# Ordering of the second layer norm's centring step for the last batch on the Vector engine

A Trainium2 kernel in raw Bass, reviewed for correctness before it was run.

## The reference

~~~python
import numpy as np
import jax
import jax.numpy as jnp
def _softmax(x, axis=-1):
    return jax.nn.softmax(x, axis=axis)
def _gelu(x):
    return jax.nn.gelu(x, approximate=True)
def _silu(x):
    return jax.nn.silu(x)
def _sigmoid(x):
    return jax.nn.sigmoid(x)
def _layernorm(x, axis=-1, eps=1e-05):
    m = jnp.mean(x, axis=axis, keepdims=True)
    v = jnp.var(x, axis=axis, keepdims=True)
    return (x - m) / jnp.sqrt(v + eps)
def _scatter_add(tgt, idx, src, axis=0):
    return tgt.at[idx].add(src)
def _segment_sum(src, seg, n):
    return jax.ops.segment_sum(src, seg, n)
kernel_name = 'mk_adaln_d1_jaxref_r8_41a9a2'
def setup_inputs(seed: int=0):
    np.random.seed(seed)
    _w = jnp.asarray
    def _L0_attn_setup():
        import jax, jax.numpy as jnp
        import numpy as np
        NUM_HEADS = 16
        key = jax.random.key(seed)
        k1, k2, k3 = jax.random.split(key, 3)
        B, S, H = (2, 256, 256)
        x = jax.random.normal(k1, (B, S, H), dtype=jnp.float32)
        lim_qkv = (6.0 / (H + 3 * H)) ** 0.5
        lim_out = (6.0 / (H + H)) ** 0.5
        Wqkv = jax.random.uniform(k2, (3 * H, H), jnp.float32, -lim_qkv, lim_qkv)
        bqkv = jnp.zeros((3 * H,), jnp.float32)
        Wout = jax.random.uniform(k3, (H, H), jnp.float32, -lim_out, lim_out)
        bout = jnp.zeros((H,), jnp.float32)
        return {'x': x, 'Wqkv': Wqkv, 'bqkv': bqkv, 'Wout': Wout, 'bout': bout}
    _L0_attn_in = _L0_attn_setup()
    def _L0_ffn_setup():
        import jax, jax.numpy as jnp
        import numpy as np
        E, H, I = (8, 256, 512)
        TOP_K = 1
        B, S = (1, 256)
        key = jax.random.key(seed)
        ks = jax.random.split(key, 7)
        std = 0.02
        return {'hidden_states': jax.random.normal(ks[0], (B, S, H), dtype=jnp.float32), 'router_w': jax.random.normal(ks[1], (E, H), dtype=jnp.float32) * std, 'gate_up_proj': jax.random.normal(ks[2], (E, H, 2 * I), dtype=jnp.float32) * std, 'down_proj': jax.random.normal(ks[3], (E, I, H), dtype=jnp.float32) * std, 'shared_gate_w': jax.random.normal(ks[4], (H, I), dtype=jnp.float32) * std, 'shared_up_w': jax.random.normal(ks[5], (H, I), dtype=jnp.float32) * std, 'shared_down_w': jax.random.normal(ks[6], (I, H), dtype=jnp.float32) * std}
    _L0_ffn_in = _L0_ffn_setup()
    _L0_c = _w((lambda *s: np.random.randn(*s).astype(np.float32) * 0.05)(4, 256))
    _L0_wmod = _w((lambda *s: np.random.randn(*s).astype(np.float32) * 0.05)(256, 6 * 256) * 256 ** (-0.5))
    _d = {'L0_attn_x': _L0_attn_in['x'], 'L0_attn_Wqkv': _L0_attn_in['Wqkv'], 'L0_attn_bqkv': _L0_attn_in['bqkv'], 'L0_attn_Wout': _L0_attn_in['Wout'], 'L0_attn_bout': _L0_attn_in['bout'], 'L0_ffn_router_w': _L0_ffn_in['router_w'], 'L0_ffn_gate_up_proj': _L0_ffn_in['gate_up_proj'], 'L0_ffn_down_proj': _L0_ffn_in['down_proj'], 'L0_ffn_shared_gate_w': _L0_ffn_in['shared_gate_w'], 'L0_ffn_shared_up_w': _L0_ffn_in['shared_up_w'], 'L0_ffn_shared_down_w': _L0_ffn_in['shared_down_w'], 'L0_c': _L0_c, 'L0_wmod': _L0_wmod}
    _x0 = _d['L0_attn_x']
    _d['L0_attn_x'] = jax.random.normal(jax.random.fold_in(jax.random.key(seed), 1), (4, 512, 256), dtype=_x0.dtype)
    del _x0
    return _d
def reference(L0_attn_x, L0_attn_Wqkv, L0_attn_bqkv, L0_attn_Wout, L0_attn_bout, L0_ffn_router_w, L0_ffn_gate_up_proj, L0_ffn_down_proj, L0_ffn_shared_gate_w, L0_ffn_shared_up_w, L0_ffn_shared_down_w, L0_c, L0_wmod):
    def _L0_attn_ref(x, Wqkv, bqkv, Wout, bout):
        import jax, jax.numpy as jnp
        import numpy as np
        NUM_HEADS = 16
        B, S, H = x.shape
        nh = NUM_HEADS
        hd = H // nh
        qkv = jnp.einsum('bsh,oh->bso', x, Wqkv) + bqkv
        q, k, v = jnp.split(qkv, 3, axis=-1)
        q = q.reshape(B, S, nh, hd).transpose(0, 2, 1, 3)
        k = k.reshape(B, S, nh, hd).transpose(0, 2, 1, 3)
        v = v.reshape(B, S, nh, hd).transpose(0, 2, 1, 3)
        scale = hd ** (-0.5)
        scores = jnp.einsum('bhqd,bhkd->bhqk', q, k) * scale
        causal = jnp.triu(jnp.ones((S, S), dtype=bool), k=1)
        scores = jnp.where(causal, -jnp.inf, scores)
        attn = jax.nn.softmax(scores, axis=-1)
        out = jnp.einsum('bhqk,bhkd->bhqd', attn, v)
        out = out.transpose(0, 2, 1, 3).reshape(B, S, H)
        return jnp.einsum('bsh,oh->bso', out, Wout) + bout
    def _L0_ffn_ref(hidden_states, router_w, gate_up_proj, down_proj, shared_gate_w, shared_up_w, shared_down_w):
        import jax, jax.numpy as jnp
        import numpy as np
        E, H, I = (8, 256, 512)
        TOP_K = 1
        B, S = (1, 256)
        orig_shape = hidden_states.shape
        x = hidden_states.reshape(-1, H)
        T = x.shape[0]
        logits = x @ router_w.T
        top_vals, top_idx = jax.lax.top_k(logits, TOP_K)
        scores = jnp.full_like(logits, -jnp.inf)
        scores = scores.at[jnp.arange(T)[:, None], top_idx].set(top_vals)
        scores = jax.nn.sigmoid(scores.astype(jnp.float32)).astype(logits.dtype)
        xr = x[None, :, :] * scores.T[:, :, None]
        gate_up = jnp.einsum('eth,ehf->etf', xr, gate_up_proj)
        gate, up = jnp.split(gate_up, 2, axis=-1)
        routed = jnp.einsum('etf,efh->eth', up * jax.nn.silu(gate), down_proj)
        routed_sum = routed.sum(axis=0)
        shared = jax.nn.silu(x @ shared_gate_w) * (x @ shared_up_w) @ shared_down_w
        return (shared + routed_sum).reshape(orig_shape)
    x = L0_attn_x
    mod = (_silu(L0_c) @ L0_wmod).reshape(L0_c.shape[0], 6, 1, -1)
    sa, ca, ga, sb, cb, gb = (mod[:, 0], mod[:, 1], mod[:, 2], mod[:, 3], mod[:, 4], mod[:, 5])
    ga = (2 * (ga >= 0) - 1) * jnp.maximum(jnp.abs(ga), 0.25)
    gb = (2 * (gb >= 0) - 1) * jnp.maximum(jnp.abs(gb), 0.25)
    h = _layernorm(x, axis=-1) * (1 + ca) + sa
    x = x + ga * _L0_attn_ref(h, L0_attn_Wqkv, L0_attn_bqkv, L0_attn_Wout, L0_attn_bout)
    h = _layernorm(x, axis=-1) * (1 + cb) + sb
    x = x + gb * _L0_ffn_ref(h, L0_ffn_router_w, L0_ffn_gate_up_proj, L0_ffn_down_proj, L0_ffn_shared_gate_w, L0_ffn_shared_up_w, L0_ffn_shared_down_w)
    return x
_drawn_inputs = setup_inputs
def setup_inputs(seed=0):
    import zlib
    import numpy as np
    out = dict(_drawn_inputs(seed))
    spreads = {'L0_attn_bqkv': (0.0, 0.309), 'L0_attn_bout': (0.0, 0.332)}
    factors = {'L0_ffn_router_w': 8.0,
     'L0_ffn_gate_up_proj': 8.0,
     'L0_ffn_down_proj': 8.0,
     'L0_ffn_shared_gate_w': 8.0,
     'L0_ffn_shared_up_w': 8.0,
     'L0_ffn_shared_down_w': 8.0}
    for name, (base, spread) in spreads.items():
        noise = np.random.default_rng([zlib.crc32(name.encode()), seed]).standard_normal(out[name].shape)
        drawn = base * np.exp(spread * noise) if base else spread * noise
        out[name] = jnp.asarray(drawn.astype(out[name].dtype))
    for name, factor in factors.items():
        out[name] = (out[name] * factor).astype(out[name].dtype)
    return out
~~~

## The kernel before

This version failed with a data race:

~~~text
RaceCondition: Single-core race (core 0)
READ(mv2) without proper synchronization with prior op WRITE(mv2) which is DVE instruction #437, but this READ is only synchronized with DVE instructions through #436.
Prior Instruction I-2833 : DVE BNStatsAggregate wait:S[s_dv]>=55 out=[dt.float32@mv2_set+24:[[32, 128], [1, 2]]] in=[dt.float32@st2_set+72:[[96, 128], [1, 6]]] 
Current Instruction I-2845 : DVE TensorScalarPtr out=[dt.float32@rowg_set+2048:[[4096, 128], [1, 256]]] in=[dt.float32@x_sb_set+3072:[[4096, 128], [1, 256]], dt.float32@mv2_set+24:[[32, 128], [1, 1]], dt.float32@W_set+26272:[[32768, 128], [1, 256]]] op0=AluOpType.subtract reverse0=False op1=AluOpType.mult reverse1=False apply_transpose=False is_tensor_scalar_addr=False is_scalar_tensor_tensor=True is_tensor_tensor_scan=False negate_second_output=False  update:S[s_hm]++1
~~~

Parts that the change does not touch are left out, as marked.

~~~python
import numpy as np
import concourse.bass as bass
from concourse import mybir
from contextlib import ExitStack
F32, F16, BF16, I32 = mybir.dt.float32, mybir.dt.float16, mybir.dt.bfloat16, mybir.dt.int32
U32 = mybir.dt.uint32
ALU = mybir.AluOpType
ACT = mybir.ActivationFunctionType
AX = mybir.AxisListType
P = 128
B, S, H = 4, 512, 256
NH, HD = 16, 16
E, I = 8, 512
TT = S // P
NT = B * TT
KC = H // P
FC = I // P
RT = NT + E - 1
WS = 64.0
EPS = 1e-5
WE = KC * 2 * I + FC * H
WX = 2 * WE
OOB = 1 << 20
NEG = -1e30
UNITS = 11
BU = 4 * UNITS
CUM = [4, 8, 10, 11]
STEP = 1024
RG = 8
YR = 4
NEAR = 3
GAP = 10240
DEEP = 1
DIRECT = 9
BOUNCED = 3 * (E + 1) - DIRECT
POOL_LOW = (0, 1, 2, 4, 6, 9, 10, 12, 14, 15, 17)
NG = 4
# ... lines 38 to 45 left out
SIDE = [(1, "max", 0, 1), (4, "v", 1, 0), (5, "stats1", 2, 0), (6, "v", 1, 1),
# ... lines 47 to 53 left out
LAST = [(3, "up", 0, 0), (7, "hidden", 0, 0), (8, "up", 0, 1), (12, "hidden", 0, 1), (13, "up", 0, 2),
        (17, "hidden", 0, 2), (18, "up", 0, 3), (24, "hidden", 0, 3), (28, "down", 0, 0),
        (31, "down", 0, 1)]
SPLITS = {-1: {20: 0, 30: 1, 36: 2},
# ... lines 58 to 68 left out
def build(nc, x, wqkvT, bqkv, bqkc, woutT, bout, rwT, gup, down, sgw, suw, sdw, cT, wmod, out):
    ctx = ExitStack()
    with ctx:
        def sb(name, shape, dt=F32):
            return ctx.enter_context(nc.sbuf_tensor(name, shape, dt))
        def sem(name):
            return ctx.enter_context(nc.semaphore(name))
        qk_d = nc.dram_tensor("qk_d", [2, 2, NH, 3, HD, S], F16).ap()
        ng_d = nc.dram_tensor("ng_d", [2, 2, 2, 32, P], F16).ap()
        mod_d = nc.dram_tensor("mod_d", [B, 4 * H], F32).ap()
        w_d = nc.dram_tensor("w_d", [BOUNCED, P, 2, STEP], F16).ap()
        h2_d = nc.dram_tensor("h2_d", [B * S, 2 * H], F32).ap()
        W = sb("W", [P, (E + 1) * WX + GAP], F16)
# ... lines 82 to 184 left out
        PT = [probs[:, pt_at[j]:pt_at[j] + 4 * (S - P * j)].rearrange("p (i n) -> p i n", i=4)
# ... lines 186 to 200 left out
        bank = [ctx.enter_context(nc.psum_tensor(f"bank{i}", [P, 512], F32)) for i in range(8)]
        S0, S1, T0, T1, T2, OTb, M0, M1 = bank
        SB = [S0, S1, T2]
# ... lines 204 to 257 left out
        s_x2 = sem("s_x2")
        s_mv2 = sem("s_mv2")
        s_rstd2 = sem("s_rstd2")
        s_hm = sem("s_hm")
# ... lines 262 to 317 left out
        QU, KU = query_units(), key_units()
# ... lines 319 to 348 left out
        NU = len(unit_list)
# ... lines 350 to 503 left out
        def _(po):
# ... lines 505 to 612 left out
            for b in range(-1, B):
                for n in range(BU):
# ... lines 615 to 620 left out
                    for job, c, k in side_jobs(b, n):
# ... lines 622 to 627 left out
                        elif job == "stats2":
                            rstd(ve2, mv2, rs2, c, s_mv2, s_rstd2)
                        elif job == "scale2":
                            modulate2(c, k)
# ... lines 632 to 636 left out
            for t in range(TT):
                rows(B - 2, t)
            rstd(ve2, mv2, rs2, B - 1, s_mv2, s_rstd2)
            def gather(r):
                if r >= RG:
# ... lines 642 to 663 left out
        def _(ac):
# ... lines 665 to 757 left out
                    ac.wait_ge(s_y, TT * (n // FC))
                a.activation(hT[:, 0, n % FC], hid[:, n % 2], ACT.Copy).then_inc(s_hh, 1)
            h_parts(0, 0)
            h_parts(0, 1)
            for u in range(4):
                qk_parts(0, u)
            ac.wait_ge(s_mp, 1)
            ac.wait_ge(s_wl, 1)
            for c, bk in enumerate((T0, T1)):
                a.activation(mraw[:, 512 * c:512 * (c + 1)], bk[0:B, :], ACT.Copy).then_inc(s_mr, 1)
            other_high()
            for b in range(-1, B):
                for n in range(BU):
                    G = NG * b + n // UNITS
                    if b >= 0:
                        exps(BU * b + n)
                    if n % UNITS == 4 and G > 0:
                        outs(G - 1)
                    for job, c, k in side_jobs(b, n):
                        if job == "turn":
                            h_parts(c, k)
                        elif job == "qk":
                            qk_parts(c, k)
                        elif job == "attn":
                            attn_high(c, k)
                        elif job == "h2":
                            h2_high(c, k)
                        elif job == "expo":
                            expo(c)
                        elif job == "up":
                            silu(FC * c + k)
                        elif job == "hidden":
                            hidden_high(FC * c + k)
                    if n in SPLITS[b]:
                        split_high(SPLITS[b][n])
            outs(NG * B - 1)
            expo(B - 2)
            silu(4)
            attn_high(B - 1, 0)
            attn_high(B - 1, 1)
            hidden_high(4)
            for n in range(5, 8):
                silu(n)
                hidden_high(n)
            silu(8)
            h2_high(B - 1, 0)
            h2_high(B - 1, 1)
            silu(9)
            ac.wait_ge(s_top, B)
            a.activation(srow[:, TT * (B - 1):NT], top[:, TT * (B - 1):NT], ACT.Sigmoid).then_inc(s_sg, 1)
            ac.wait_ge(s_sg, 1)
            rows(B - 1)
            hidden_high(8)
            for n in range(10, 14):
                silu(n)
                hidden_high(n - 1)
            hidden_high(12)
            hidden_high(13)
            for n in (14, 15):
                silu(n)
                hidden_high(n)
            def routed_high(r):
                ac.wait_ge(s_rht, r + 1)
                if r >= 2:
                    ac.wait_ge(s_ry, r - 1)
                a.activation(rhT[:, r % 2, 0].rearrange("p f n -> p (f n)"), T1[:, :],
                             ACT.Copy).then_inc(s_rhh, 1)
            def rows_in_high(r):
                ac.wait_ge(s_rxt, r + 1)
                if r >= 2:
                    ac.wait_ge(s_ru, r - 1)
                a.activation(xT[r % 2][:, 0:H], T0[:, 0:H], ACT.Copy).then_inc(s_rxh, 1)
            rows_in_high(0)
            for r in range(RT + 1):
                if r:
                    routed_high(r - 1)
                if r < RT:
                    ac.wait_ge(s_rg, r + 1)
                    if r >= 2:
                        ac.wait_ge(s_rhid, r - 1)
                    a.activation(g32[:, r % 2], [S0, M0][r % 2][:, :], ACT.Silu, scale=1.0 / WS).then_inc(s_rsilu, 1)
                if r + 1 < RT:
                    rows_in_high(r + 1)
        @block.vector
        def _(ve):
            v = nc.vector
            n_dv = [0]
            def link(ins):
                n_dv[0] += 1
                ins.then_inc(s_dv, 1)
                ve.wait_ge(s_dv, n_dv[0])
            def stats1(b):
                ve.wait_ge(s_x[b], 16)
                for t in range(TT):
                    i = v.bn_stats(st1[:, TT * b + t], x_sb[:, TT * b + t])
                link(i)
                for t in range(TT):
                    i = v.bn_aggr(mv1[:, TT * b + t], st1[:, TT * b + t])
                i.then_inc(s_mv, 1)
            def norm1(b):
                ve.wait_ge(s_rstd, b + 1)
                ve.wait_ge(s_mv, b + 1)
                if b:
                    ve.wait_ge(s_xt, KC * b)
                for t in range(TT):
                    n = TT * b + t
                    v.tensor_scalar(xn[:, t], x_sb[:, n], mv1[:, n, 0:1], rs1[:, n:n + 1],
                                    ALU.subtract, ALU.mult).then_inc(s_xn, 1)
            def v_out(b, k):
                ve.wait_ge(s_qkv, 6 * b + 5 + k)
                if k == 0 and b == 0:
                    ve.wait_ge(s_const, 3)
                if k == 0 and b >= 2:
                    ve.wait_ge(s_pv, 16 * (b - 1))
                for t in (2 * k, 2 * k + 1):
                    dst = v1[b % 2][:, NH * 17 * t:NH * 17 * (t + 1)].rearrange("p (h d) -> p h d", d=17)
                    src = M1[:, H * (t % 2):H * (t % 2 + 1)].rearrange("p (h d) -> p h d", d=HD)
                    v.scalar_tensor_tensor(dst[:, :, 0:HD], src, 1.0 / WS,
                                           bvb.rearrange("p (h d) -> p h d", d=HD),
                                           ALU.mult, ALU.add).then_inc(s_v, 1)
            def modulation_columns():
                ve.wait_ge(s_mc, 1)
                ve.wait_ge(s_bias, 48)
                v.tensor_copy(sac[:, :, :], T2[:, 0:8].rearrange("p (k b) -> p k b", k=KC))
                v.tensor_scalar(cac[:, :, :], T2[:, 8:16].rearrange("p (k b) -> p k b", k=KC),
                                1.0, None, ALU.add)
                v.tensor_scalar(bqk[:, 0:2], bqk[:, 0:2], 0.25, None, ALU.mult).then_inc(s_col, 1)
            def low_qkv():
                ve.wait_ge(s_wh, 1)
                v.scalar_tensor_tensor(wq16[:, 1], wq_s, WS, wq16[:, 0], ALU.mult,
                                       ALU.subtract).then_inc(s_wl, 1)
            def low_others():
                ve.wait_ge(s_wh, 3)
                v.scalar_tensor_tensor(wo16[:, 1], wo_s, WS, wo16[:, 0], ALU.mult, ALU.subtract)
                v.scalar_tensor_tensor(rw16[:, 1], rw_s[:, :, :], WS, rw16[:, 0], ALU.mult,
                                       ALU.subtract).then_inc(s_wl, 1)
            def maxima(N):
                b, gr = N // BU, N % BU // UNITS
                t, i, m = QU[N % UNITS]
                w = P * (t + 1)
                par, hp0 = group_heads(gr)
                ve.wait_ge(s_s1, N + 1)
                if N % BU == 0 and b >= 2:
                    ve.wait_ge(s_mt, 2 * (b - 1))
                v.tensor_reduce(mx_v[:, b % 2, hp0 // 4, par, i:i + m, t],
                                SB[N % 3][:, 0:m * w].rearrange("p (i n) -> p i n", i=m),
                                AX.X, ALU.max).then_inc(s_mx, 1)
            def negate(b, f):
                ve.wait_ge(s_mt, 2 * b + f + 1)
                if b or f:
                    ve.wait_ge(s_ngw, 16 * (2 * b + f))
                link(v.tensor_scalar(negm[:, 0], M1[0:32, 0:P], -1.0, None, ALU.mult))
                v.scalar_tensor_tensor(negm[:, 1], M1[0:32, 0:P], -1.0, negm[:, 0], ALU.mult,
                                       ALU.subtract).then_inc(s_neg, 1)
            def normalise(G):
                b, gr = G // NG, G % NG
                ve.wait_ge(s_rt, G + 1)
                if b and gr == 0:
                    ve.wait_ge(s_at, KC * b)
                src = M0[:, :].rearrange("p (t i d) -> p t i d", t=TT, i=4)
                r = rec[:, G % 2, :].rearrange("p (t i) -> p t i", t=TT)
                link(v.reciprocal(r, src[:, :, :, HD]))
                par, hp0 = group_heads(gr)
                dst = an.rearrange("p t (h two d) -> p two t h d", two=2, d=HD)[:, par, :, hp0:hp0 + 4]
                v.tensor_tensor(dst, src[:, :, :, 0:HD], r.unsqueeze(3).to_broadcast([P, TT, 4, HD]),
                                ALU.mult).then_inc(s_nrm, 1)
            def attn_low(b, k):
                ve.wait_ge(s_ath, KC * b + k + 1)
                if b and k == 0:
                    ve.wait_ge(s_o, TT * b)
                v.tensor_tensor(aT[:, 1, k], side_bank("attn", b, k)[:, :], aT[:, 0, k],
                                ALU.subtract).then_inc(s_atl, 1)
            def residual(b, k):
                for t in (2 * k, 2 * k + 1):
                    n = TT * b + t
                    if t % 2 == 0:
                        ve.wait_ge(s_o, n + 2)
                    if t == 0:
                        ve.wait_ge(s_xb, b + 1)
                        if b:
                            ve.wait_ge(s_ht, 2 * b)
                            ve.wait_ge(s_rows, TT * b)
                    link(v.scalar_tensor_tensor(o1[:, t], side_bank("out", b, k)[:, H * (t % 2):H * (t % 2 + 1)],
                                                1.0 / WS, bc[:, b % 2, 0:H], ALU.mult, ALU.mult))
                    v.tensor_tensor(x_sb[:, n], x_sb[:, n], o1[:, t], ALU.add).then_inc(s_x2, 1)
            def stats2(b):
                ve.wait_ge(s_x2, TT * (b + 1))
                for t in range(TT):
                    i = v.bn_stats(st2[:, TT * b + t], x_sb[:, TT * b + t])
                link(i)
                for t in range(TT):
                    i = v.bn_aggr(mv2[:, TT * b + t], st2[:, TT * b + t])
                i.then_inc(s_mv2, 1)
            def scale2(b, t):
                n = TT * b + t
                ve.wait_ge(s_mv2, b + 1)
                ve.wait_ge(s_rstd2, b + 1)
                v.tensor_scalar(h2f[:, t], x_sb[:, n], mv2[:, n, 0:1], rs2[:, n:n + 1],
                                ALU.subtract, ALU.mult).then_inc(s_hm, 1)
            def centre2(b):
                for t in range(TT):
                    n = TT * b + t
                    v.scalar_tensor_tensor(h2f[:, t], x_sb[:, n], mv2[:, n, 0:1], bc[:, b % 2, 2 * H:3 * H],
                                           ALU.subtract, ALU.mult).then_inc(s_hm, 1)
            def modulate2(b):
                ve.wait_ge(s_hm, TT * (b + 1))
                ve.wait_ge(s_rstd2, b + 1)
                for t in range(TT):
                    n = TT * b + t
                    v.scalar_tensor_tensor(h2f[:, t], h2f[:, t], rs2[:, n:n + 1], bc[:, b % 2, H:2 * H],
                                           ALU.mult, ALU.add).then_inc(s_h2v, 1)
            def h2_low(b, k):
                ve.wait_ge(s_hta, 2 * b + k + 1)
                v.tensor_tensor(h2T[:, 1, k, S * b:S * (b + 1)], side_bank("h2", b, k)[:, :],
                                h2T[:, 0, k, S * b:S * (b + 1)], ALU.subtract).then_inc(s_htd, 1)
            def logits(b):
                ve.wait_ge(s_r, b + 1)
                v.tensor_scalar(lg[:, TT * b:TT * (b + 1), :],
                                side_bank("route", b, 0)[:, 0:TT * E].rearrange("p (t e) -> p t e", t=TT),
                                1.0 / WS, None, ALU.mult).then_inc(s_lg, 1)
                ve.wait_ge(s_lg, b + 1)
                v.tensor_reduce(top[:, TT * b:TT * (b + 1)], lg[:, TT * b:TT * (b + 1), :], AX.X,
                                ALU.max).then_inc(s_top, 1)
            def score(b):
                ve.wait_ge(s_expo, b + 1)
                c = slice(TT * b, TT * (b + 1))
                link(v.tensor_scalar(ex[:, c], ex[:, c], 1.0, None, ALU.add))
                v.reciprocal(srow[:, c], ex[:, c]).then_inc(s_srow, 1)
            def split_low(k):
                if k in POOL_LOW:
                    return
                ve.wait_ge(s_eh, k + 1)
                v.scalar_tensor_tensor(split_part(k, 1), staged(k), WS, split_part(k, 0), ALU.mult,
                                       ALU.subtract).then_inc(s_el, 1)
            def hidden(n):
                ve.wait_ge(s_silu, n + 1)
                ve.wait_ge(s_u, n + 1)
                if n >= 2:
                    ve.wait_ge(s_hh, n - 1)
                    ve.wait_ge(s_hl, n - 1)
                scale = 1.0 / WS
                if n < FC * DEEP:
                    scale = 0.5 / WS ** 2
                    link(v.scalar_tensor_tensor(g32[:, n % 2], g32[:, n % 2], 1.0, up_banks(n)[0][:, :],
                                                ALU.add, ALU.mult))
                v.scalar_tensor_tensor(hid[:, n % 2], up_banks(n)[1][:, :], scale, g32[:, n % 2],
                                       ALU.mult, ALU.mult).then_inc(s_hid, 1)
            def hidden_low(n):
                ve.wait_ge(s_hh, n + 1)
                ve.wait_ge(s_hid, n + 1)
                if n >= FC and n % FC == 0:
                    ve.wait_ge(s_y, TT * (n // FC))
                v.tensor_tensor(hT[:, 1, n % FC], hid[:, n % 2], hT[:, 0, n % FC], ALU.subtract).then_inc(s_hl, 1)
            def add_shared(n):
                ve.wait_ge(s_ye, n + 1)
                v.tensor_tensor(x_sb[:, n], x_sb[:, n], yo[:, n % 2], ALU.add).then_inc(s_x3, 1)
            def shared_out(b, half):
                for t in (2 * half, 2 * half + 1):
                    n = TT * b + t
                    if b < DEEP:
                        y = M1[:, H * (t % 2):H * (t % 2 + 1)]
                        ve.wait_ge(s_y, TT * b + 2 * half + 2)
                    else:
                        y = [T2, OTb][half][:, H * (t % 2):H * (t % 2 + 1)]
                        ve.wait_ge(s_y, TT * b + 2 * half + 2)
                    if n == 0:
                        ve.wait_ge(s_gbb, 16)
                    if n >= 2:
                        ve.wait_ge(s_x3, n - 1)
                    v.scalar_tensor_tensor(yo[:, n % 2], y, 1.0 / WS, gbb[:, b],
                                           ALU.mult, ALU.mult).then_inc(s_ye, 1)
                for t in (2 * half, 2 * half + 1):
                    add_shared(TT * b + t)
            stats1(0)
            norm1(0)
            modulation_columns()
            low_qkv()
            v.memset(qs[0].rearrange("p h two n -> p (h two n)").bitcast(F32), 0.0)
            for r in range(2):
                for p0 in (32, 96):
                    i = v.memset(ks[r][p0:p0 + 32], 1.0)
                i.then_inc(s_zero, 1)
            for b in range(-1, B):
                for n in range(BU):
                    G = NG * b + n // UNITS
                    if b + 1 < B:
                        maxima(BU * (b + 1) + n)
                    if n % UNITS == 7 and G > 0:
                        normalise(G - 1)
                    if b < 0 and n == 22:
                        low_others()
                    for job, c, k in side_jobs(b, n):
                        if job == "max":
                            negate(c, k)
                        elif job == "v":
                            v_out(c, k)
                        elif job == "stats1":
                            stats1(c)
                        elif job == "norm1":
                            norm1(c)
                        elif job == "attn":
                            attn_low(c, k)
                        elif job == "out":
                            residual(c, k)
                        elif job == "stats2":
                            stats2(c)
                        elif job == "scale2":
                            scale2(c, k)
                        elif job == "h2":
                            h2_low(c, k)
                        elif job == "score":
                            score(c)
                        elif job == "route":
                            logits(c)
                        elif job == "up":
                            hidden(FC * c + k)
                        elif job == "hidden":
                            hidden_low(FC * c + k)
                        elif job == "down":
                            shared_out(c, k)
                    if n in SPLITS[b]:
                        split_low(SPLITS[b][n])
            normalise(NG * B - 1)
            score(B - 2)
            def route():
                ve.wait_ge(s_top, B)
                ve.wait_ge(s_const, 5)
                link(v.tensor_tensor(oh[:, :, :], lg[:, :, :], top[:, :].unsqueeze(2).to_broadcast([P, NT, E]),
                                     ALU.is_equal))
                link(v.tensor_tensor(ohw[:, :, :], oh[:, :, :], iw[:, :].unsqueeze(1).to_broadcast([P, NT, E]),
                                     ALU.mult))
                link(v.tensor_reduce(wtop[:, :], ohw[:, :, :], AX.X, ALU.max))
                link(v.tensor_tensor(oh[:, :, :], ohw[:, :, :], wtop[:, :].unsqueeze(2).to_broadcast([P, NT, E]),
                                     ALU.is_equal))
                v.tensor_copy(oh16[:, :, :], oh[:, :, :]).then_inc(s_oh, 1)
            def slots():
                ve.wait_ge(s_rank, 1)
                count = T1[:, NT * E:NT * E + E]
                rank = T1[:, 0:NT * E].rearrange("p (t e) -> p t e", t=NT)
                link(v.tensor_tensor(cmpc[:, :, :], count.unsqueeze(2).to_broadcast([P, E, NT]),
                                     ij[:, :].unsqueeze(1).to_broadcast([P, E, NT]), ALU.is_gt))
                link(v.tensor_reduce(ntile[:, :], cmpc[:, :, :], AX.X, ALU.add))
                link(v.tensor_tensor_scan(ends[:, :], onesE[:, :], ntile[:, :], 0.0, ALU.mult, ALU.add))
                link(v.tensor_tensor(base[:, :], ends[:, :], ntile[:, :], ALU.subtract))
                link(v.tensor_scalar(base[:, :], base[:, :], float(P), None, ALU.mult))
                link(v.tensor_tensor(posf[:, :, :], rank, base[:, :].unsqueeze(1).to_broadcast([P, NT, E]),
                                     ALU.add))
                link(v.tensor_tensor(posf[:, :, :], posf[:, :, :], oh[:, :, :], ALU.mult))
                link(v.tensor_reduce(posr[:, :], posf[:, :, :], AX.X, ALU.add))
            def one_hots():
                link(v.tensor_copy(pos_i[:, :], posr[:, :]))
                link(v.tensor_scalar(pos_i[:, :], pos_i[:, :], ~(P - 1), None, ALU.bitwise_and))
                link(v.tensor_copy(poshi[:, :], pos_i[:, :]))
                link(v.tensor_tensor(poslo[:, :], posr[:, :], poshi[:, :], ALU.subtract))
                link(v.tensor_tensor(ohh[:, :, :], itp[:, :].unsqueeze(1).to_broadcast([P, NT, RT]),
                                     poshi[:, :].unsqueeze(2).to_broadcast([P, NT, RT]), ALU.is_equal))
                v.tensor_tensor(ohv[:, :, :], ohh[:, :, :], idp[:, :].unsqueeze(2).to_broadcast([P, NT, RT]),
                                ALU.mult).then_inc(s_pos, 1)
                for c in range(0, NT, 4):
                    v.tensor_tensor(ohl[:, c:c + 4], il[:, :].unsqueeze(1).to_broadcast([P, 4, P]),
                                    poslo[:, c:c + 4].unsqueeze(2).to_broadcast([P, 4, P]),
                                    ALU.is_equal).then_inc(s_ohl, 1)
            def experts():
                link(v.tensor_tensor(tec[:, :, :], it[:, :].unsqueeze(2).to_broadcast([P, RT, E]),
                                     ends[:, :].unsqueeze(1).to_broadcast([P, RT, E]), ALU.is_ge))
                link(v.tensor_reduce(tef[:, :], tec[:, :, :], AX.X, ALU.add))
                link(v.tensor_scalar(teg[:, :], tef[:, :], E - NEAR + 0.5, float(GAP), ALU.is_lt, ALU.mult))
                link(v.tensor_scalar(tef[:, :], tef[:, :], -float(WX), float(E * WX), ALU.mult, ALU.add))
                v.tensor_tensor(te_i[:, :], tef[:, :], teg[:, :], ALU.add).then_inc(s_te, 1)
            def places():
                ve.wait_ge(s_inv, 1)
                inv = T1[:, H:H + RT]
                v.tensor_scalar(gidx[:, :], inv, -1.0, 0.0, ALU.add, ALU.max).then_inc(s_gi, 1)
                link(v.tensor_scalar(pad[:, :], inv, 0.5, float(OOB), ALU.is_lt, ALU.mult))
                v.scalar_tensor_tensor(sidx[:, :], inv, -1.0, pad[:, :], ALU.add, ALU.add).then_inc(s_si, 1)
            hidden(4)
            attn_low(B - 1, 0)
            attn_low(B - 1, 1)
            hidden_low(4)
            hidden(5)
            residual(B - 1, 0)
            residual(B - 1, 1)
            stats2(B - 1)
            hidden(6)
            hidden_low(5)
            centre2(B - 1)
            hidden(7)
            modulate2(B - 1)
            hidden_low(6)
            hidden_low(7)
            hidden(8)
            h2_low(B - 1, 0)
            h2_low(B - 1, 1)
            hidden(9)
            logits(B - 1)
            route()
            shared_out(1, 0)
            hidden_low(8)
            slots()
            hidden_low(9)
            hidden(10)
# ... lines 1159 to 1206 left out
        def _(pe):
# ... lines 1208 to 1394 left out
            for b in range(-1, B):
                for n in range(BU):
                    G = NG * b + n // UNITS
# ... lines 1398 to 1540 left out
_INS = ["x", "wqkvT", "bqkv", "bqkc", "woutT", "bout", "rwT", "gup", "down", "sgw", "suw", "sdw", "cT", "wmod"]
def kernel(L0_attn_x, L0_attn_Wqkv, L0_attn_bqkv, L0_attn_Wout, L0_attn_bout, L0_ffn_router_w,
# ... lines 1543 to 1554 left out
    for name in _INS:
        a = np.ascontiguousarray(given[name])
        arrays["in_" + name] = a
        args.append(nc.dram_tensor("in_" + name, a.shape, mybir.dt.from_np(a.dtype), kind="ExternalInput").ap())
    args.append(nc.dram_tensor("out_0", (B, S, H), F32, kind="ExternalOutput").ap())
# ... lines 1560 to 1563 left out
~~~

## The change

The last batch's second layer norm is split so that the Vector engine need not sit idle while Pool computes the reciprocal deviation. `centre2` forms (x − mean) times the modulation scale, and `modulate2` later multiplies by `rs2` and adds the shift. The change makes `centre2` wait on `s_mv2`, the semaphore that `stats2` raises after its last `bn_aggr`. The means are then known to be written before they are read as per-partition scalars.

~~~diff
--- before.py
+++ after.py
@@ -954,8 +954,9 @@
                 ve.wait_ge(s_rstd2, b + 1)
                 v.tensor_scalar(h2f[:, t], x_sb[:, n], mv2[:, n, 0:1], rs2[:, n:n + 1],
                                 ALU.subtract, ALU.mult).then_inc(s_hm, 1)
             def centre2(b):
+                ve.wait_ge(s_mv2, b + 1)
                 for t in range(TT):
                     n = TT * b + t
                     v.scalar_tensor_tensor(h2f[:, t], x_sb[:, n], mv2[:, n, 0:1], bc[:, b % 2, 2 * H:3 * H],
                                            ALU.subtract, ALU.mult).then_inc(s_hm, 1)
~~~

## The check

The check is the build for the chip, then a run in the instruction-level simulator with its race detector on. The run must end, and the outputs must be finite and agree with the reference within bounds. The ways it can end:

A. it passes
B. a data race: two accesses to the same memory (SBUF, PSUM or DRAM) that nothing orders, a PSUM bank conflict among them
C. a semaphore race: a wait that different increments can meet, or an increment or clear that is not ordered with a wait and can change what the wait sees
D. deadlock or hang: instructions wait on each other for ever, whether the build finds the cycle, the simulator stops, or the run times out
E. NaN or inf turns up in an output or on the way
F. wrong values: finite, but they differ from the reference by more than the check allows
G. a read of memory that was never written or still holds another tile's data, or an access out of bounds
H. the build refuses the kernel: no space, an operand or instruction that the hardware rules do not allow, or a check of the builder such as low-precision accumulation
I. the chip stops the program with an error

## The review, before the run

**The reported race.** `stats2(B - 1)` writes `mv2[:, 12..15]` with four `bn_aggr` instructions. Only the last carries `i.then_inc(s_mv2, 1)`. `centre2` reads `mv2[:, n, 0:1]` on the same engine. The Trainium skill's VectorE page says the pipeline drain does not make a same-engine read after write safe, and that a semaphore does. The old path had no such wait. The intervening `hidden(6)` and `hidden_low(5)` wait on other semaphores, and the last `link` in `stats2` covers only `bn_stats`. That matches the report, which shows synchronisation through #436 and the write at #437.

**Count on `s_mv2`.** `stats2` runs once per batch, three times in the loop and once in the tail, so the semaphore ends at 4. `centre2(3)` waits for `b + 1` = 4. Only the tail's `stats2` can supply that fourth increment. It sits on the last of four in-order `bn_aggr`, so all four means are covered. `scale2` already uses the same wait.

**Deadlock.** The fourth increment comes earlier in the same Vector program and depends on nothing after it. Pool's `rstd(ve2, mv2, rs2, B - 1, s_mv2, s_rstd2)` also needs only the statistics. `modulate2` then waits for `s_rstd2` = 4. Before that `rstd`, Pool runs `rows(B - 2, t)`. The `score(B - 2)` that these rows should need comes before the Vector tail. No cycle is visible.

**Other operands of `centre2`.**
- `x_sb`: `residual` raises `s_x2`, and `stats2` waits for `TT * (b + 1)` = 16. Safe.
- `h2f` as output: its earlier readers are covered by `residual`'s waits `s_ht >= 2 * b` = 6 and `s_rows >= TT * b` = 12. The trace places `h2f` inside `rowg`. If `o1` shares those bytes, its reads are behind the `s_x2` wait.
- `bc`: the trace shows it inside `W`, at float 26272. `residual` waits for `s_xb >= b + 1` before reading `bc[:, b % 2, 0:H]`. That covers columns 2H:3H only if the whole row is ready when `s_xb` rises. The code that fills it is not shown.

**`modulate2`.** It waits for `s_hm >= TT * (b + 1)` = 16. `scale2` gives 12 over three batches and `centre2` gives 4, so all centring writes are complete. `rs2` is ordered by `s_rstd2`. The in-place update is elementwise.

**`s_h2v`.** The Vector engine raises it four times for the last batch. `residual(3)` waits for six `s_ht` increments, which should come from transposes that consumed Pool's earlier output. Pool's earlier output would then be ordered before these four.

**Reuse of `bc` bytes.** Float 26272 is half-word 52544. With `WX` = 6144 and `GAP` = 10240, expert 2 occupies half-words 47104 to 53248. The weight reload there must follow the last read of `bc`. A wait on the final `s_h2v` would cover both `centre2` and `modulate2`, since they complete in order. That reload is not shown, and the old run stopped before reaching it.

**Rest of the Vector tail.** In `route`, `slots`, `one_hots`, `experts` and `places`, each dependent step is behind a `link` or a named semaphore. `hidden(9)` needs `s_hh` and `s_hl` at 8, and both come from steps for n = 7 that precede it. Scalar issues `silu(8)` before `h2_high` and `silu(9)` before its wait on `s_top`, so the two programs agree.

**Numerics.** (x − m)·(1 + cb)·rstd + sb is the reference formula reassociated in float32. It requires `bc[:, :, 2H:3H]` to hold 1 + cb already, which is not visible. Both tensor inputs of the new operation are float32 in SBUF and start at partition 0.

**Least trusted place.** The bytes of `bc` inside `W`: who completes columns 2H:3H, and what holds back expert 2's reload. The added wait closes the reported fault, and every visible neighbour is ordered.

Chances: A 0.68, B 0.15, C 0.03, D 0.04, E 0.01, F 0.06, G 0.01, H 0.01, I 0.01.

Forecast: A

## The result

The version failed with a data race.

~~~text
RaceCondition: Single-core race (core 0)
WRITE(W) without proper synchronization with prior op WRITE(W) which is Activation instruction #336, but this WRITE is only synchronized with Activation instructions through #334.
Prior Instruction I-1751 : ACT Activation wait:S[s_y]>=12 out=[dt.float16@W_set+22528:[[65536, 128], [1, 512]]] in=[dt.float32@W_set+10240:[[32768, 128], [1, 512]], 0, 1, 0] func=ActivationFunctionType.Copy  update:S[s_hh]++1
Current Instruction I-1754 : ACT Activation wait:S[s_y]>=12 out=[dt.float16@W_set+22528:[[65536, 128], [1, 512]]] in=[dt.float32@W_set+10240:[[32768, 128], [1, 512]], 0, 1, 0] func=ActivationFunctionType.Copy  update:S[s_hh]++1
~~~

## The repair

A later version passed the same check. Against the failing version:

~~~diff
--- before.py
+++ after.py
@@ -805,19 +805,18 @@
             silu(9)
             ac.wait_ge(s_top, B)
             a.activation(srow[:, TT * (B - 1):NT], top[:, TT * (B - 1):NT], ACT.Sigmoid).then_inc(s_sg, 1)
             ac.wait_ge(s_sg, 1)
             rows(B - 1)
             hidden_high(8)
             for n in range(10, 14):
                 silu(n)
                 hidden_high(n - 1)
-            hidden_high(12)
             hidden_high(13)
             for n in (14, 15):
                 silu(n)
                 hidden_high(n)
             def routed_high(r):
                 ac.wait_ge(s_rht, r + 1)
                 if r >= 2:
                     ac.wait_ge(s_ry, r - 1)
                 a.activation(rhT[:, r % 2, 0].rearrange("p f n -> p (f n)"), T1[:, :],
~~~

## Why

The fault is in the Scalar engine's tail, where `hidden_high(12)` is called twice. The loop is

`for n in range(10, 14):`
`    silu(n)`
`    hidden_high(n - 1)`

Its last trip, n = 13, issues `hidden_high(12)`. The next lines are `hidden_high(12)` and `hidden_high(13)`. The tail's printed calls are therefore 4, 5, 6, 7, 8, 9, 10, 11, 12, 12, 13, 14, 15. With 0 to 3, which `LAST` lists, that makes seventeen copies for sixteen chunks.

The message identifies the chunk. Where `n >= FC and n % FC == 0`, `hidden_high(n)` waits with `ac.wait_ge(s_y, TT * (n // FC))`, and it writes `hT[:, 0, n % FC]`. A wait value of 12 with TT = 4 and FC = 4 means n is 12. Both printed instructions carry that wait, so they have the same n. Only 12 is called twice. Both printed instructions have the same destination, the same source (`hid[:, 0]`), the same wait and the same increment of `s_hh`.

Nothing orders the second copy after the first. A normal reuse of a slot comes four chunks later, behind a higher value of `s_y`. The duplicate waits for 12 again, which the first copy already needed. The first copy's `s_hh` increment is not shown to be waited for by the second. The detector therefore knows Scalar only through #334, while the prior write is #336.

The extra increment also shifts the count. `hidden_low(n)` waits for `s_hh >= n + 1`. After the first copy of chunk 12 the count is 13, and the duplicate makes it 14. `hidden_low(13)` waits for 14, so the duplicate can satisfy it before `hidden_high(13)` has written `hT[:, 0, 1]`. It would then subtract the high half of chunk 9. In the same way `hidden_low(14)` can be released by `hidden_high(13)`, and `hidden_low(15)` by `hidden_high(14)`. No run above shows this effect (not run).

The duplicate was already in the earlier version, and the change to `centre2` did not cause it. The earlier run stopped first, at the unordered read of `mv2`. This run got past that point. The Scalar tail reaches chunk 12 only after `ac.wait_ge(s_top, B)`, and the fourth `s_top` comes from `logits(B - 1)`, which follows `centre2(B - 1)` on the Vector engine. The added `s_mv2` wait did its work and uncovered the next fault.

The repair deletes the stray `hidden_high(12)` and nothing else. This is a cure: the second write is gone, and the increments of `s_hh` match the chunk numbers again. A version with that one deletion passed the check.

The evidence does not settle which wait gives synchronisation through #334, because the opening lines of `hidden_high` are left out. The call of `hidden_low(13)` and any waits of the Tensor engine on `s_hh` are left out too.

## On a chip

The double write alone probably stores the same bytes: the PSUM page of the Trainium skill gives ScalarE a strict FIFO queue, and `hidden(14)`, which next overwrites `hid[:, 0]`, waits for a `silu` issued after the duplicate. The extra `s_hh` increment could do real harm, since `hidden_low(13)` could subtract a stale high half and give wrong values. This rests on the code and that page, and was not run.

## The review in hindsight

The review was right that the added wait is correctly counted and closes the `mv2` race. It missed the fault in the Scalar tail. Besides the count of `s_hh` for `hidden(9)`, its one step there was "Scalar issues `silu(8)` before `h2_high` and `silu(9)` before its wait on `s_top`, so the two programs agree." That comparison stopped at the wait on `s_top`, before the `range(10, 14)` loop, and the rest of the tail was assumed to agree. The sentence stands in "Rest of the Vector tail", whose other steps are Vector's.

The closing claim, "every visible neighbour is ordered", was therefore too wide. Expanding the printed loop gives chunks 9, 10, 11 and 12, and the next printed line is `hidden_high(12)`. Counting calls against `s_hh`, seventeen against the sixteen that the indices allow, would have shown it before any run. `hidden_low`, which is printed, shows why the count matters: it waits for `n + 1`.

The review gave B a chance of 0.15, but its least trusted place was the bytes of `bc` inside `W` and a weight reload, which is another place. It did observe that "the old run stopped before reaching it" about that reload. The same observation applied to all code that runs after `centre2`, on every engine.

## What to carry to other kernels

When a run stops at its first race, the code that executes later is still untested on every engine, so a correct fix of the reported race may only uncover the next one. Write out the index sequence of hand-peeled or software-pipelined tails, including the lines just after a loop that uses `n - 1`, and check that each index occurs once. Then compare the total increments of each counting semaphore with the values its waiters derive from the index: one extra call both repeats a write and can release later waiters early.
